# A change to a kernel

A Trainium2 kernel in Tile for eight cores. Each change is traced through the code before it is run; then its result is given, and at the end why.

## The inputs

From the reference program:

~~~python
kernel_name = 'mk_sandwich_d1_jaxref_r4_043234'
_drawn_inputs = setup_float32
def setup_float32(seed: int=0):
    np.random.seed(seed)
    _w = jnp.asarray
    def _L0_attn_setup():
        import jax, jax.numpy as jnp
        import numpy as np
        D_MODEL = 256
        N_HEADS = 32
        HEAD_DIM = D_MODEL // N_HEADS
        EPS = 1e-05
        key = jax.random.key(0)
        ks = jax.random.split(key, 6)
        B, S = (2, 512)
        scale = 1.0 / np.sqrt(D_MODEL)
        return {'x': jax.random.normal(ks[0], (B, S, D_MODEL), dtype=jnp.float32), 'Wqkv_w': jax.random.normal(ks[1], (3 * D_MODEL, D_MODEL), dtype=jnp.float32) * scale, 'Wqkv_b': jax.random.normal(ks[2], (3 * D_MODEL,), dtype=jnp.float32) * 0.01, 'gn_w': jnp.ones((D_MODEL,), dtype=jnp.float32), 'gn_b': jnp.zeros((D_MODEL,), dtype=jnp.float32), 'out_w': jax.random.normal(ks[3], (D_MODEL, D_MODEL), dtype=jnp.float32) * scale, 'out_b': jax.random.normal(ks[4], (D_MODEL,), dtype=jnp.float32) * 0.01}
    _L0_attn_in = _L0_attn_setup()
    def _L0_ffn_setup():
        import jax, jax.numpy as jnp
        import numpy as np
        TOP_K = 2
        def _ffn(x, gw, uw, dw):
            return jax.nn.silu(x @ gw.T) * (x @ uw.T) @ dw.T
        key = jax.random.key(0)
        ks = jax.random.split(key, 8)
        w = lambda k, shape: jax.random.normal(k, shape, jnp.float32) * 0.02
        return dict(x=jax.random.normal(ks[0], (4, 512, 256), jnp.float32), gate_w=w(ks[1], (8, 256)), expert_gate=w(ks[2], (8, 704, 256)), expert_up=w(ks[3], (8, 704, 256)), expert_down=w(ks[4], (8, 256, 704)), shared_gate=w(ks[5], (704, 256)), shared_up=w(ks[6], (704, 256)), shared_down=w(ks[7], (256, 704)))
    _L0_ffn_in = _L0_ffn_setup()
    _d = {'L0_attn_x': _L0_attn_in['x'], 'L0_attn_Wqkv_w': _L0_attn_in['Wqkv_w'], 'L0_attn_Wqkv_b': _L0_attn_in['Wqkv_b'], 'L0_attn_gn_w': _L0_attn_in['gn_w'], 'L0_attn_gn_b': _L0_attn_in['gn_b'], 'L0_attn_out_w': _L0_attn_in['out_w'], 'L0_attn_out_b': _L0_attn_in['out_b'], 'L0_ffn_gate_w': _L0_ffn_in['gate_w'], 'L0_ffn_expert_gate': _L0_ffn_in['expert_gate'], 'L0_ffn_expert_up': _L0_ffn_in['expert_up'], 'L0_ffn_expert_down': _L0_ffn_in['expert_down'], 'L0_ffn_shared_gate': _L0_ffn_in['shared_gate'], 'L0_ffn_shared_up': _L0_ffn_in['shared_up'], 'L0_ffn_shared_down': _L0_ffn_in['shared_down']}
    _x0 = _d['L0_attn_x']
    _d['L0_attn_x'] = jax.random.normal(jax.random.fold_in(jax.random.key(0), 1), (8, 512, 256), dtype=_x0.dtype)
    del _x0
    return _d
def setup_float32(seed=0):
    import zlib
    import numpy as np
    out = dict(_drawn_inputs(seed))
    spreads = {'L0_attn_gn_w': (1.0, 0.2), 'L0_attn_gn_b': (0.0, 0.1)}
    factors = {}
    for name, (base, spread) in spreads.items():
        noise = np.random.default_rng([zlib.crc32(name.encode()), seed]).standard_normal(out[name].shape)
        drawn = base * np.exp(spread * noise) if base else spread * noise
        out[name] = jnp.asarray(drawn.astype(out[name].dtype))
    for name, factor in factors.items():
        out[name] = (out[name] * factor).astype(out[name].dtype)
    return out
def setup_inputs():
    return {k: jnp.asarray(v).astype(jnp.bfloat16) for k, v in setup_float32(0).items()}
~~~

## The kernel

This version passes the check below.

~~~python
from concourse import mybir
import concourse.bass as bass
from concourse.libnrt import PhysicalAddress, get_dma_mask_from_physical, logical_to_physical_core_id
F32 = mybir.dt.float32
F16 = mybir.dt.float16
BF = mybir.dt.bfloat16
ALU = mybir.AluOpType
AF = mybir.ActivationFunctionType
AX = mybir.AxisListType
ENG = mybir.EngineType
NE = 8
R1 = 32
R2 = 64
HB = 2 * R1
C = 2 * HB + R2
NS = 4
FT = 6
EPS = 1e-5
def input_shard_spec():
    return {"L0_attn_x": (("core_a", "core_b", "hbm"), None, None)}
def kernel(tc, ins, outs):
    nc = tc.nc
    out = outs[0]
    x = ins["L0_attn_x"]
    G8 = [list(range(8))]
    V, S, PE, GP, SP = nc.vector, nc.scalar, nc.tensor, nc.gpsimd, nc.sync
    with tc.sbuf_pool(name="cst", bufs=1) as cst, tc.sbuf_pool(name="wrk", bufs=1) as wrk, \
            tc.sbuf_pool(name="rot", bufs=2) as rot, tc.psum_pool(name="ps", bufs=4) as ps:
        def bank(dt=F32, n=512, name="b", tag="b"):
            return ps.tile([128, n], dt, name=name, tag=tag)
        xs = wrk.tile([128, 4, 256], BF, name="xs")
        for i, q in ((0, SP), (1, S)):
            q.dma_start(out=xs[:, 2 * i:2 * i + 2, :],
                        in_=x[0, 256 * i:256 * i + 256, :].rearrange("(n p) d -> p n d", p=128))
        wqkvT = cst.tile([128, 2, 768], BF, name="wqkvT")
        SP.dma_start_transpose(out=wqkvT[:], in_=ins["L0_attn_Wqkv_w"][:, :])
        bkv = cst.tile([1, 512], BF, name="bkv")
        SP.dma_start(out=bkv[:], in_=ins["L0_attn_Wqkv_b"][256:768].unsqueeze(0))
        bkvb = cst.tile([128, 512], BF, name="bkvb")
        SP.dma_start(out=bkvb[:], in_=ins["L0_attn_Wqkv_b"][256:768].unsqueeze(0).broadcast_to([128, 512]))
        bq = cst.tile([128, 2], BF, name="bq")
        SP.dma_start(out=bq[:], in_=ins["L0_attn_Wqkv_b"][0:256].rearrange("(b p) -> p b", p=128),
                     allow_slow_non_contiguous=True)
        woT = cst.tile([128, 2, 256], BF, name="woT")
        SP.dma_start_transpose(out=woT[:], in_=ins["L0_attn_out_w"][:, :])
        wgus = cst.tile([128, 2, 2, 704], BF, name="wgus")
        SP.dma_start_transpose(out=wgus[:, :, 0, :], in_=ins["L0_ffn_shared_gate"][:, :])
        SP.dma_start_transpose(out=wgus[:, :, 1, :], in_=ins["L0_ffn_shared_up"][:, :])
        wds = cst.tile([128, FT, 256], BF, name="wds")
        SP.dma_start_transpose(out=wds[:, 0:5, :], in_=ins["L0_ffn_shared_down"][:, 0:640])
        SP.dma_start_transpose(out=wds[:, 5:6, :], in_=ins["L0_ffn_shared_down"][:, 576:704])
        eg = ins["L0_ffn_expert_gate"][:, :, :].rearrange("e f d -> (e f) d")
        eu = ins["L0_ffn_expert_up"][:, :, :].rearrange("e f d -> (e f) d")
        ed = ins["L0_ffn_expert_down"][:, :, :].rearrange("e d f -> (e d) f")
        wgu = cst.tile([128, 2, 2, NE * 704], BF, name="wgu")
        wd = cst.tile([128, 5, NE * 256], BF, name="wd")
        wdl = cst.tile([128, 1, NE * 256], BF, name="wdl")
        for q in range(4):
            t = slice(1408 * q, 1408 * q + 1408)
            SP.dma_start_transpose(out=wgu[:, :, 0, t], in_=eg[t, :])
            SP.dma_start_transpose(out=wgu[:, :, 1, t], in_=eu[t, :])
            if q == 0:
                SP.dma_start_transpose(out=wdl[:], in_=ed[:, 576:704])
            SP.dma_start_transpose(out=wd[:, :, 512 * q:512 * q + 512], in_=ed[512 * q:512 * q + 512, 0:640])
        zer = cst.tile([128, 512], BF, name="zer")
        V.memset(zer[:], 0.0)
        junk = cst.tile([128, 4], F32, name="junk")
        epst = cst.tile([128, 1], F32, name="epst")
        V.memset(epst[:], EPS)
        S.activation(junk[:, 0:1], epst[:], AF.Sqrt)
        nhalf = cst.tile([128, 2], F32, name="nhalf")
        V.memset(nhalf[:], -0.5)
        one1 = cst.tile([1, 128], BF, name="one1")
        V.memset(one1[:], 1.0)
        warm = bank(name="warm")
        for _ in range(9):
            PE.matmul(warm[:], lhsT=zer[:, 0:128], rhs=zer[:], start=True, stop=True)
        idn = cst.tile([128, 128], F16, name="idn")
        GP.memset(idn[:], 0.0)
        GP.affine_select(out=idn[:], in_=idn[:], compare_op=ALU.not_equal, fill=1.0, base=0,
                         pattern=[[-1, 128]], channel_multiplier=1)
        idb = cst.tile([128, 128], BF, name="idb")
        GP.tensor_copy(idb[:], idn[:])
        bd = cst.tile([128, 16, 8], F32, name="bd")
        GP.memset(bd[:], 0.125)
        GP.affine_select(out=bd[:], in_=bd[:], compare_op=ALU.is_ge, fill=0.0, base=0,
                         pattern=[[-8, 16], [0, 8]], channel_multiplier=1)
        GP.affine_select(out=bd[:], in_=bd[:], compare_op=ALU.is_ge, fill=0.0, base=7,
                         pattern=[[8, 16], [0, 8]], channel_multiplier=-1)
        bdf = bd[:].rearrange("p a b -> p (a b)")
        bm = cst.tile([128, 128], F32, name="bm")
        GP.tensor_scalar(bm[:], bdf, 8.0, None, ALU.mult)
        ones = cst.tile([128, 128], F16, name="ones")
        GP.memset(ones[:], 1.0)
        tri = cst.tile([128, 128], F16, name="tri")
        GP.affine_select(out=tri[:], in_=ones[:], compare_op=ALU.is_ge, fill=0.0, base=0,
                         pattern=[[1, 128]], channel_multiplier=-1)
        iot = cst.tile([128, R2, 32], F16, name="iot")
        GP.iota(iot[:], pattern=[[1, R2], [0, 32]], base=1, channel_multiplier=0, allow_small_or_imprecise_dtypes=True)
        io8 = cst.tile([128, 8], F32, name="io8")
        GP.iota(io8[:], pattern=[[1, 8]], base=0, channel_multiplier=0, allow_small_or_imprecise_dtypes=True)
        gnw = cst.tile([128, 2], BF, name="gnw")
        gnb = cst.tile([128, 2], BF, name="gnb")
        for t, src in ((gnw, ins["L0_attn_gn_w"][:]), (gnb, ins["L0_attn_gn_b"][:])):
            GP.dma_start(out=t[:], in_=src.rearrange("(b p) -> p b", p=128), allow_slow_non_contiguous=True)
        ob = cst.tile([1, 256], BF, name="ob")
        GP.dma_start(out=ob[:], in_=ins["L0_attn_out_b"][:].unsqueeze(0))
        gw8 = cst.tile([8, 256], BF, name="gw8")
        GP.dma_start(out=gw8[:], in_=ins["L0_ffn_gate_w"][:, :])
        hs = wrk.tile([128, FT, 512], BF, name="hs")
        GP.memset(hs[0:64, 5, :], 0.0)
        hC, hA = [], []
        for e in range(4):
            for l, n, nm in ((hC, C, "hC"), (hA, C - HB, "hA")):
                t = wrk.tile([128, FT, n], BF, name=nm + str(e))
                GP.memset(t[0:64, 5, :], 0.0)
                l.append(t)
        hB = wrk.tile([128, FT, 2, NE - NS, R1], BF, name="hB")
        GP.memset(hB[0:64, 5], 0.0)
        def after(first, then, why):
            tc.add_manual_dep(first.ins, then.ins.name, mybir.DependencyInfo(
                mybir.DependencyClass.NoSync, mybir.DependencyReason.DATA), reason=why)
        wmix = cst.tile([128, NE, 2, 128], BF, name="wmix")
        wmixs = cst.tile([128, 2, 128], BF, name="wmixs")
        def mix(e, behind=None):
            a, off, t = (wgus, 0, wmixs[:]) if e == NE else (wgu, 704 * e, wmix[:, e])
            ins_ = GP.tensor_copy(t.rearrange("p k (g f) -> p k g f", g=2), a[:, :, :, off + 640:off + 704])
            if behind is not None:
                after(ins_, behind, "pool order")
        last = {}
        def ln_stats(src, i, st, mv):
            last["bn"] = V.bn_stats(st[:, i, :], src)
            return V.bn_aggr(mv[:, i, :], st[:, i, :])
        def rstd_of(mv, rs):
            S.activation(rs, mv, AF.Sqrt, bias=epst[:])
            V.reciprocal(rs, rs)
        def rstd_pool(mv, rs):
            GP.tensor_scalar(rs, mv, EPS, None, ALU.add)
            return GP.tensor_tensor(rs, rs, nhalf[:, 0:mv.shape[1]], ALU.pow)
        def half(i):
            return slice(2 * i, 2 * i + 2)
        def transposed(dst, src, hh, evac):
            tr_ = []
            p = bank(F16, 1024, "pT")
            pv = p[:, 0:512].rearrange("p (k t) -> p k t", k=2)
            for i in range(2):
                for k in range(2):
                    tr_.append(PE.transpose(pv[:, k, 128 * i:128 * i + 128],
                                            src[:, 2 * hh + i, 128 * k:128 * k + 128], idn[:]))
            evac(dst[:, :, 256 * hh:256 * hh + 256], pv)
            return tr_
        st1 = wrk.tile([128, 4, 6], F32, name="st1")
        mv1 = wrk.tile([128, 4, 2], F32, name="mv1")
        rs1 = wrk.tile([128, 4], F32, name="rs1")
        xn = wrk.tile([128, 4, 256], F16, name="xn")
        xnT = wrk.tile([128, 2, 512], F16, name="xnT")
        for hh in range(2):
            for i in range(2 * hh, 2 * hh + 2):
                ln_stats(xs[:, i, :], i, st1, mv1)
                rstd_of(mv1[:, i, 1:2], rs1[:, i:i + 1])
                V.tensor_scalar(xn[:, i, :], xs[:, i, :], mv1[:, i, 0:1], rs1[:, i:i + 1], ALU.subtract, ALU.mult)
            tr = transposed(xnT, xn, hh, V.tensor_copy if hh else S.copy)[-1]
        kv = wrk.tile([128, 4, 512], BF, name="kv")
        for i in range(4):
            p = bank(tag="f")
            if i % 2:
                after(PE.matmul(p[:], lhsT=one1[:], rhs=bkv[:], start=True, stop=False), tr, "bias behind the transposes")
            for k in range(2):
                PE.matmul(p[:], lhsT=xnT[:, k, 128 * i:128 * i + 128], rhs=wqkvT[:, k, 256:768],
                          start=(k == 0 and i % 2 == 0), stop=(k == 1))
            if i % 2:
                S.copy(kv[:, i, :], p[:])
            else:
                V.tensor_tensor(kv[:, i, :], p[:], bkvb[:], ALU.add)
        qT = wrk.tile([128, 2, 512], BF, name="qT")
        for b in range(2):
            p = bank()
            for k in range(2):
                PE.matmul(p[:], lhsT=wqkvT[:, k, 128 * b:128 * b + 128], rhs=xnT[:, k, :],
                          start=(k == 0), stop=(k == 1))
            S.activation(qT[:, b, :], p[:], AF.Identity, bias=bq[:, b:b + 1])
        M = wrk.tile([128, 2, 128], BF, name="M")
        for b in range(2):
            p = bank()
            for i in range(4):
                PE.matmul(p[:, 0:128], lhsT=kv[:, i, 128 * b:128 * b + 128],
                          rhs=kv[:, i, 256 + 128 * b:256 + 128 * b + 128], start=(i == 0), stop=(i == 3))
            V.tensor_tensor(M[:, b, :], p[:, 0:128], bm[:], ALU.mult)
        st2 = wrk.tile([128, 2, 6], F32, name="st2")
        mv2 = wrk.tile([128, 2, 3], F32, name="mv2")
        gn = wrk.tile([128, 2, 3], F32, name="gn")
        gv = wrk.tile([128, 2], F32, name="gv")
        gsc = wrk.tile([128, 2], F32, name="gsc")
        gbi = wrk.tile([128, 2], F32, name="gbi")
        pc = []
        for b in range(2):
            p = bank(name="ctx", tag="f")
            PE.matmul(p[:], lhsT=M[:, b, :], rhs=qT[:, b, :], start=True, stop=True)
            pc.append(p)
        po = [bank(name="po") for _ in range(4)]
        for p in po:
            PE.matmul(p[:, 0:256], lhsT=one1[:], rhs=ob[:], start=True, stop=False)
        pg = bank(name="pgn", tag="f")
        for b in range(2):
            V.bn_stats(st2[:, b, :], pc[b][:])
            V.bn_aggr(mv2[:, b, 0:2], st2[:, b, :])
            V.scalar_tensor_tensor(mv2[:, b, 1:2], mv2[:, b, 0:1], mv2[:, b, 0:1], mv2[:, b, 1:2], ALU.mult, ALU.add)
            GP.tensor_scalar(mv2[:, b, 2:3], mv2[:, b, 0:1], -1.0, None, ALU.mult)
        PE.matmul(pg[:, 0:6], lhsT=bdf, rhs=mv2[:].rearrange("p b c -> p (b c)"), start=True, stop=True)
        V.tensor_copy(gn[:].rearrange("p b c -> p (b c)"), pg[:, 0:6])
        for b in range(2):
            c = slice(b, b + 1)
            V.scalar_tensor_tensor(gv[:, c], gn[:, b, 0:1], gn[:, b, 2:3], gn[:, b, 1:2], ALU.mult, ALU.add)
        V.tensor_scalar(gv[:], gv[:], 0.0, None, ALU.max)
        rstd_of(gv[:], gv[:])
        V.tensor_tensor(gsc[:], gv[:], gnw[:], ALU.mult)
        for b in range(2):
            c = slice(b, b + 1)
            V.scalar_tensor_tensor(gbi[:, c], gn[:, b, 2:3], gsc[:, c], gnb[:, c], ALU.mult, ALU.add)
        gT = wrk.tile([128, 2, 512], F16, name="gT")
        for hh in range(2):
            t = slice(256 * hh, 256 * hh + 256)
            S.activation(gT[:, 0, t], pc[0][:, t], AF.Identity, bias=gbi[:, 0:1], scale=gsc[:, 0:1])
            V.tensor_scalar(gT[:, 1, t], pc[1][:, t], gsc[:, 1:2], gbi[:, 1:2], ALU.mult, ALU.add)
        st3 = wrk.tile([128, 4, 6], F32, name="st3")
        mv3 = wrk.tile([128, 4, 2], F32, name="mv3")
        rs3 = wrk.tile([128, 4], F32, name="rs3")
        x1 = wrk.tile([128, 4, 256], F32, name="x1")
        st4 = wrk.tile([128, 4, 6], F32, name="st4")
        mv4 = wrk.tile([128, 4, 2], F32, name="mv4")
        rs4 = wrk.tile([128, 4], F32, name="rs4")
        x2 = wrk.tile([128, 4, 256], F16, name="x2")
        for i in range(4):
            p = po[i]
            for b in range(2):
                PE.matmul(p[:, 0:256], lhsT=gT[:, b, 128 * i:128 * i + 128], rhs=woT[:, b, :],
                          start=False, stop=(b == 1))
        x2T = wrk.tile([128, 2, 512], F16, name="x2T")
        big = wrk.tile([128, 256], F32, name="big")
        bigq = wrk.tile([128, 256], BF, name="bigq")
        warm3 = bank(name="warm3", tag="f")
        sm3 = wrk.tile([128, 4], F32, name="sm3")
        nm3 = wrk.tile([128, 4], F32, name="nm3")
        for hh in range(2):
            for i in range(2 * hh, 2 * hh + 2):
                c = slice(i, i + 1)
                if hh == 0:
                    ln_stats(po[i][:, 0:256], i, st3, mv3)
                    act = S.activation(rs3[:, c], mv3[:, i, 1:2], AF.Sqrt, bias=epst[:])
                    V.reciprocal(rs3[:, c], rs3[:, c])
                else:
                    after(S.activation(big[:], po[i][:, 0:256], AF.Identity, accum_out=sm3[:, c]), act,
                          "second half behind the first on the scalar engine")
                    GP.tensor_scalar(nm3[:, c], sm3[:, c], -1.0 / 4096, None, ALU.mult)
                    S.activation(bigq[:] if i == 2 else big[:], po[i][:, 0:256], AF.Square, bias=nm3[:, c], scale=1.0 / 16,
                                 accum_out=mv3[:, i, 1:2])
                    rstd_pool(mv3[:, i, 1:2], rs3[:, c])
                    if i == 2:
                        for _ in range(11):
                            PE.matmul(warm3[:, 0:256], lhsT=bigq[:, 0:128], rhs=bigq[:], start=True, stop=True)
                ins_ = V.scalar_tensor_tensor(x1[:, i, :], po[i][:, 0:256], rs3[:, c], xs[:, i, :], ALU.mult, ALU.add)
                if hh:
                    after(ins_, dve, "second half behind the first on the vector engine")
                agg = ln_stats(x1[:, i, :], i, st4, mv4)
                if hh == 0:
                    sq4 = S.activation(rs4[:, c], mv4[:, i, 1:2], AF.Sqrt, bias=epst[:])
                    V.reciprocal(rs4[:, c], rs4[:, c])
                else:
                    pow4 = rstd_pool(mv4[:, i, 1:2], rs4[:, c])
                for j in (i,) if hh == 0 else (2, 3) if i == 3 else ():
                    ins_ = V.tensor_scalar(x2[:, j, :], x1[:, j, :], mv4[:, j, 0:1], rs4[:, j:j + 1],
                                           ALU.subtract, ALU.mult)
                    if hh:
                        after(ins_, agg, "statistics first")
            dve = ins_
            tr2 = transposed(x2T, x2, hh, V.tensor_copy)
        GP.tensor_scalar(mv3[:, 2:4, 0], nm3[:, 2:4], -16.0, None, ALU.mult)
        silu0 = S.activation(junk[:, 1:2], epst[:], AF.Silu)
        after(silu0, sq4, "one table switch")
        gT8 = cst.tile([128, 2, 8], BF, name="gT8")
        pgt = bank(BF, 1024, "pgt")
        for k in range(2):
            PE.transpose(pgt[:, 8 * k:8 * k + 8], gw8[:, 128 * k:128 * k + 128], idb[0:8, 0:8])
        V.tensor_copy(gT8[:].rearrange("p a b -> p (a b)"), pgt[:, 0:16])
        pl = bank(name="pl")
        for i in range(4):
            for k in range(2):
                PE.matmul(pl[:, 8 * i:8 * i + 8], lhsT=x2T[:, k, 128 * i:128 * i + 128], rhs=gT8[:, k, :],
                          start=(k == 0), stop=(k == 1))
        lg = wrk.tile([128, 4, 8], F32, name="lg")
        V.tensor_copy(lg[:].rearrange("p a b -> p (a b)"), pl[:, 0:32])
        mx = wrk.tile([128, 4, 8], F32, name="mx")
        mi = wrk.tile([128, 4, 8], mybir.dt.uint32, name="mi")
        for i in range(4):
            V.max(mx[:, i, :], lg[:, i, :])
            V.max_index(mi[:, i, :], mx[:, i, :], lg[:, i, :])
        mif = wrk.tile([128, 4, 2], F32, name="mif")
        V.tensor_copy(mif[:], mi[:, :, 0:2])
        mk = wrk.tile([128, 4, 8], F16, name="mk")
        mk2 = wrk.tile([128, 4, 8], F16, name="mk2")
        i8b = io8[:].unsqueeze(1).broadcast_to([128, 4, 8])
        V.tensor_tensor(mk[:], i8b, mif[:, :, 0:1].broadcast_to([128, 4, 8]), ALU.is_equal)
        V.tensor_tensor(mk2[:], i8b, mif[:, :, 1:2].broadcast_to([128, 4, 8]), ALU.is_equal)
        V.tensor_tensor(mk[:], mk[:], mk2[:], ALU.add)
        pr = bank(name="pr")
        prv = pr[:, 0:32].rearrange("p (a b) -> p a b", a=4)
        PE.matmul(prv, lhsT=tri[:], rhs=mk[:], start=True, stop=True)
        rm = wrk.tile([128, 4, 8], F16, name="rm")
        V.tensor_tensor(rm[:], prv, mk[:], ALU.mult)
        mo = wrk.tile([128, 4, 8], F16, name="mo")
        V.tensor_scalar(mo[:], rm[:], R1 + 0.5, None, ALU.is_gt)
        pr2 = bank(name="pr2")
        pv2 = pr2[:, 0:32].rearrange("p (a b) -> p a b", a=4)
        PE.matmul(pv2, lhsT=tri[:], rhs=mo[:], start=True, stop=False)
        for j in range(3):
            PE.matmul(pv2[:, j + 1:4, :], lhsT=ones[:], rhs=mo[:, j:j + 1, :].broadcast_to([128, 3 - j, 8]),
                      start=False, stop=(j == 2))
        P1 = wrk.tile([128, R1, 4, NE], F16, name="P1")
        V.tensor_tensor(P1[:].rearrange("p r i e -> p r (i e)"), iot[:, 0:R1, :],
                        rm[:].rearrange("p i e -> p (i e)").unsqueeze(1).broadcast_to([128, R1, 32]), ALU.is_equal)
        pm = wrk.tile([128, 4, 8], F16, name="pm")
        V.tensor_tensor(pm[:], pv2, mo[:], ALU.mult)
        P2 = wrk.tile([128, R2, 4, NE], F16, name="P2")
        p2_built = V.tensor_tensor(P2[:].rearrange("p r i e -> p r (i e)"), iot[:],
                        pm[:].rearrange("p i e -> p (i e)").unsqueeze(1).broadcast_to([128, R2, 32]), ALU.is_equal)
        full = wrk.tile([128, 1], mybir.dt.int32, name="full")
        V.tensor_reduce(full[96:128, :], pv2[96:128, 3, :], AX.X, ALU.max)
        f5 = wrk.tile([128, 4, 256], F32, name="f5")
        drop = wrk.tile([128, 4, 8], F32, name="drop")
        xg = wrk.tile([128, 2, 3, NE, HB], F16, name="xg")
        def dispatch1(hh):
            for k in range(2):
                p = bank()
                for j in range(2):
                    i = 2 * hh + j
                    PE.matmul(p[:, 256 * j:256 * j + 256].rearrange("p (r e) -> p r e", e=NE),
                              lhsT=x2[:, i, 128 * k:128 * k + 128], rhs=P1[:, :, i, :], start=True, stop=True)
                (S.copy if k else V.tensor_copy)(xg[:, k, 1 - hh].rearrange("p e s -> p s e"),
                                                 p[:].rearrange("p (s e) -> p s e", e=NE))
        dispatch1(0)
        dispatch1(1)
        for k in range(2):
            p = bank()
            for i in range(4):
                PE.matmul(p[:].rearrange("p (r e) -> p r e", e=NE), lhsT=x2[:, i, 128 * k:128 * k + 128],
                          rhs=P2[:, :, i, :], start=(i == 0), stop=(i == 3))
            (S.copy if k else V.tensor_copy)(xg[:, k, 2].rearrange("p e r -> p r e"),
                                             p[:].rearrange("p (r e) -> p r e", e=NE))
        pool_last = [None]
        loaded = {}
        def behind_load(ins_, eng):
            if eng in loaded:
                after(ins_, loaded.pop(eng), "the count is loaded early")
            return ins_
        def gate_up(a, off, mx_, xk, n, h, pool_mult=False, ordered=True, tag="f"):
            per = 512 // n
            def mm(o, k, g, j):
                behind_load(PE.matmul(shaped(o), lhsT=a[:, k, g, off + 128 * j:off + 128 * j + 128], rhs=xk(k),
                                      start=(k == 0), stop=(k == 1)), ENG.PE)
            def shaped(o):
                return o if len(xk(0).shape) == 2 else o.rearrange("p (a b) -> p a b", b=HB)
            def mixed(o):
                for k in range(2):
                    last["mm"] = PE.matmul(shaped(o), lhsT=mx_[:, k, :], rhs=xk(k), start=(k == 0), stop=(k == 1))
            groups = [list(range(j, min(j + per, 5))) for j in range(0, 5, per)]
            for js in groups:
                m = len(js)
                pgp, pup = bank(name="pg", tag=tag), bank(name="pu", tag=tag)
                for g, pp in ((0, pgp), (1, pup)):
                    for jj, j in enumerate(js):
                        for k in range(2):
                            mm(pp[:, jj * n:jj * n + n], k, g, j)
                tail = m < per
                if tail:
                    mixed(pgp[:, m * n:m * n + n])
                w = (m + tail) * n
                sl = rot.tile([128, 512], BF, name="sl", bufs=3) if ordered else kv[:, js[0] % 4]
                act_ = S.activation(sl[:, 0:w], pgp[:, 0:w], AF.Silu)
                behind_load(act_, ENG.Activation)
                last["silu"] = act_
                if ordered:
                    after(act_, silu0, "one table switch")
                up, mult = pup, V.tensor_tensor
                if pool_mult:
                    up, mult = rot.tile([128, 512], BF, name="su", bufs=3), GP.tensor_tensor
                    S.copy(up[:, 0:m * n], pup[:, 0:m * n])
                pool_last[0] = mult(h[:, js[0]:js[0] + m, :], sl[:, 0:m * n].rearrange("p (a b) -> p a b", a=m),
                     up[:, 0:m * n].rearrange("p (a b) -> p a b", a=m), ALU.mult)
                if pool_mult:
                    after(pool_last[0], pow4, "pool order")
                else:
                    behind_load(pool_last[0], ENG.DVE)
                if tail:
                    last["mult"] = V.tensor_tensor(h[64:128, 5, :], sl[0:64, m * n:w], pgp[64:128, m * n:w], ALU.mult)
        def wdown(e, f):
            return wdl[:, 0, 256 * e:256 * e + 256] if f == 5 else wd[:, f, 256 * e:256 * e + 256]
        ysh = wrk.tile([128, 4, 256], BF, name="ysh")
        mix(NE)
        for hh in range(2):
            t = slice(256 * hh, 256 * hh + 256)
            gate_up(wgus, 0, wmixs, lambda k: x2T[:, k, t], 256, hs[:, :, t], True)
            if hh == 0:
                for t_ in tr2:
                    after(t_, last["mm"], "the first half's matmuls first")
            if hh == 1:
                mix(0, pool_last[0])
                mix(1, pool_last[0])
                mix(2, pool_last[0])
                mix(3, pool_last[0])
        def down_shared(i):
            p = bank()
            for f in range(FT):
                PE.matmul(p[:, 0:256], lhsT=hs[:, f, 128 * i:128 * i + 128], rhs=wds[:, f, :],
                          start=(f == 0), stop=(f == FT - 1))
            return p[:, 0:256]
        for i in range(4):
            (S.copy if i % 2 else V.tensor_copy)(ysh[:, i, :], down_shared(i))
        ex = wrk.tile([128, 4, 8], F32, name="ex")
        en = wrk.tile([128, 4, 8], F32, name="en")
        V.tensor_tensor(ex[:], lg[:], mx[:, :, 0:1].broadcast_to([128, 4, 8]), ALU.subtract)
        S.activation(ex[:], ex[:], AF.Tanh, scale=0.5)
        V.tensor_scalar(en[:], ex[:], -1.0, 1.0, ALU.mult, ALU.add)
        V.reciprocal(en[:], en[:])
        V.tensor_scalar(ex[:], ex[:], 1.0, None, ALU.add)
        V.tensor_tensor(ex[:], ex[:], en[:], ALU.mult)
        Z = wrk.tile([128, 4], F32, name="Z")
        Z2 = wrk.tile([128, 4], F32, name="Z2")
        V.tensor_reduce(Z[:], ex[:], AX.X, ALU.add)
        V.tensor_tensor(ex[:], ex[:], mk[:], ALU.mult)
        V.tensor_reduce(Z2[:], ex[:], AX.X, ALU.add)
        V.scalar_tensor_tensor(Z2[:], Z[:], 1e-20, Z2[:], ALU.mult, ALU.add)
        V.reciprocal(Z2[:], Z2[:])
        w = wrk.tile([128, 4, 8], F16, name="w")
        V.tensor_tensor(w[:], ex[:], Z2[:].unsqueeze(2).broadcast_to([128, 4, 8]), ALU.mult)
        Wz = wrk.tile([128, 4, NE - NS, R1], F16, name="Wz")
        W1 = wrk.tile([128, NS, 4, R1], F16, name="W1")
        W2 = wrk.tile([128, 4, NE, R2], F16, name="W2")
        T1 = wrk.tile([128, NS, 128], F16, name="T1")
        Tz = wrk.tile([128, 4, 128], F16, name="Tz")
        T2 = wrk.tile([128, 16, 128], F16, name="T2")
        for i in range(4):
            for o, es in ((W1[:, :, (i + 2) % 4, :], slice(0, NS)), (Wz[:, i], slice(NS, NE))):
                ins_ = GP.tensor_tensor(o, P1[:, :, i, es].rearrange("p r e -> p e r"),
                                        w[:, i, es].unsqueeze(2).broadcast_to([128, es.stop - es.start, R1]), ALU.mult)
        mix(4, ins_)
        mix(5, ins_)
        SP.dma_start_transpose(out=T1[:], in_=W1[:].rearrange("p e i r -> p (e i r)"))
        SP.dma_start_transpose(out=Tz[:], in_=Wz[:].rearrange("p i e r -> p (i e r)"))
        for hh in range(2):
            t = slice(2 * hh, 2 * hh + 2)
            ins_ = GP.tensor_tensor(W2[:, t], P2[:, :, t, :].rearrange("p r i e -> p i e r"),
                                    w[:, t, :].unsqueeze(3).broadcast_to([128, 2, NE, R2]), ALU.mult)
            if hh == 0:
                mix(6, ins_)
                mix(7, ins_)
        SP.dma_start_transpose(out=T2[:], in_=W2[:].rearrange("p i e r -> p (i e r)"))
        y1 = wrk.tile([128, NS // 2, 512], BF, name="y1")
        y2 = wrk.tile([128, NS // 2, 256], BF, name="y2")
        yA = wrk.tile([128, 4, 256], BF, name="yA")
        yP = wrk.tile([128, (NE - NS) // 2, 256], BF, name="yP")
        def down(q, h, c0, n, y, evac, tag="b"):
            p = bank(tag=tag)
            for b in range(n):
                for f in range(FT):
                    for r in range(2):
                        PE.matmul(p[64 * r:64 * r + 64, 256 * b:256 * b + 256],
                                  lhsT=h[(2 * q + r) % 4][:, f, c0 + 64 * b:c0 + 64 * b + 64],
                                  rhs=wdown(2 * q + r, f), start=(f == 0), stop=(f == FT - 1))
            evac(y, p[:, 0:256 * n])
        def down1(q):
            p = bank()
            for r in range(2):
                for f in range(FT):
                    PE.matmul(p[:, 256 * r:256 * r + 256], lhsT=hC[2 * q + r][:, f, 0:128], rhs=wdown(2 * q + r, f),
                              start=(f == 0), stop=(f == FT - 1))
            S.copy(y1[:, q, :], p[:])
            down(q, hC, 128, 1, y2[:, q, :], V.tensor_copy)
        def ffn(e, segs, n, h):
            gate_up(wgu, 704 * e, wmix[:, e], lambda k: xg[:, k, segs, e, :], n, h[e % 4])
        def dropped_tokens(count):
            with tc.If(count > R2, preferred_fallthrough_block=True):
                V.tensor_scalar(drop[:], pm[:], R2 + 0.5, None, ALU.is_gt)
                V.tensor_tensor(drop[:], drop[:], w[:], ALU.mult)
                V.tensor_copy(f5[:], ysh[:])
                with tc.For_i(0, NE, 1) as e:
                    V.tensor_copy(wgus[:], wgu[:, :, :, bass.ds(e * 704, 704)])
                    V.tensor_copy(wmixs[:], wmix[:, bass.ds(e, 1)].rearrange("p a k f -> p (a k) f"))
                    V.tensor_copy(wds[:, 0:5, :], wd[:, :, bass.ds(e * 256, 256)])
                    V.tensor_copy(wds[:, 5, :], wdl[:, 0, bass.ds(e * 256, 256)])
                    for hh in range(2):
                        t = slice(256 * hh, 256 * hh + 256)
                        gate_up(wgus, 0, wmixs, lambda k: x2T[:, k, t], 256, hs[:, :, t], ordered=False, tag="b")
                    for i in range(4):
                        V.scalar_tensor_tensor(f5[:, i, :], down_shared(i), drop[:, i, bass.ds(e, 1)], f5[:, i, :],
                                               ALU.mult, ALU.add)
                V.tensor_copy(ysh[:], f5[:])
        def second_pass(e):
            pgp, pup = bank(name="pg", tag="f"), bank(name="pu", tag="f")
            def mm(o, w_):
                for k in range(2):
                    PE.matmul(o, lhsT=w_(k), rhs=xg[:, k, 0, e, :], start=(k == 0), stop=(k == 1))
            for g, pp in ((0, pgp), (1, pup)):
                for f in range(5):
                    o = 704 * e + 128 * f
                    mm(pp[:, 64 * f:64 * f + 64], lambda k: wgu[:, k, g, o:o + 128])
                if g == 0:
                    mm(pp[:, 320:384], lambda k: wmix[:, e, k, :])
            sl = rot.tile([128, 512], BF, name="sl", bufs=3)
            last["silu"] = S.activation(sl[:, 0:384], pgp[:, 0:384], AF.Silu)
            V.tensor_tensor(hB[:, 0:5, :, e - NS, :], sl[:, 0:320].rearrange("p (a j r) -> p a j r", a=5, j=2),
                            pup[:, 0:320].rearrange("p (a j r) -> p a j r", a=5, j=2), ALU.mult)
            last["mult"] = V.tensor_tensor(hB[64:128, 5, :, e - NS, :],
                                           sl[0:64, 320:384].rearrange("p (j r) -> p j r", j=2),
                                           pgp[64:128, 320:384].rearrange("p (j r) -> p j r", j=2), ALU.mult)
        def down4(o, h):
            mms = []
            for f in range(FT):
                for e in range(4):
                    mms.append(PE.matmul(o[R1 * e:R1 * e + R1, :], lhsT=h(f, e), rhs=wdown(NS + e, f),
                              start=(f == 0), stop=(f == FT - 1), tile_position=(0, R1 * e)))
            return mms
        for e in range(NE):
            if e < NS:
                ffn(e, slice(0, 3), C, hC)
            else:
                ffn(e, slice(1, 3), C - HB, hA)
            if e == 0:
                loads, (count,) = nc.values_load_multi_w_load_instructions(
                    full[127:128, 0:1], skip_runtime_bounds_check_because="it is only compared")
                for ld in loads:
                    loaded[ld.ins.engine] = ld
            if e in (2, 4):
                down1(e // 2 - 1)
            if e == NS - 1:
                dropped_tokens(count)
        p = bank(name="dA")
        for i in range(2):
            down4(p[:, 256 * i:256 * i + 256], lambda f, e: hA[e][:, f, R1 * i:R1 * i + R1])
        S.copy(yA[:, 0:2, :].rearrange("p i d -> p (i d)"), p[:])
        for q in range(2):
            down(2 + q, hA, HB, 1, yP[:, q, :], S.copy if q else V.tensor_copy, "f")
        st5 = wrk.tile([128, 4, 6], F32, name="st5")
        mv5 = wrk.tile([128, 4, 2], F32, name="mv5")
        rs5 = wrk.tile([128, 4], F32, name="rs5")
        c3 = wrk.tile([128, 4], F32, name="c3")
        after(V.tensor_tensor(c3[:], mv3[:, :, 0], rs3[:], ALU.mult), p2_built, "late")
        c5 = wrk.tile([128, 4], F32, name="c5")
        fin = wrk.tile([128, 4, 256], BF, name="fin")
        allf = wrk.tile([128, 4, 8, 256], BF, name="allf")
        comb = [bank(name="comb")[:, 0:256] for _ in range(4)]
        for i in range(4):
            PE.matmul(comb[i], lhsT=idb[:], rhs=ysh[:, i, :], start=True, stop=False)
        for q in range(NS // 2):
            for i in range(4):
                PE.matmul(comb[i], lhsT=T2[:, 4 * i + q, :], rhs=y2[:, q, :], start=False, stop=False)
        for e in range(NS):
            for i in range(4):
                g = slice(32 * ((i + 2) % 4), 32 * ((i + 2) % 4) + 32)
                PE.matmul(comb[i], lhsT=T1[g, e, :], rhs=y1[g, e // 2, 256 * (e % 2):256 * (e % 2) + 256],
                          start=False, stop=False)
        def combine(tiles):
            for i in tiles:
                p = comb[i]
                for q in range(2):
                    PE.matmul(p, lhsT=T2[:, 4 * i + 2 + q, :], rhs=yP[:, q, :], start=False, stop=False)
                PE.matmul(p, lhsT=Tz[:, i, :], rhs=yA[:, i, :], start=False, stop=True)
                ln_stats(p, i, st5, mv5)
        def finish(i):
            c = slice(i, i + 1)
            S.activation(rs5[:, c], mv5[:, i, 1:2], AF.Sqrt, bias=epst[:])
            V.reciprocal(rs5[:, c], rs5[:, c])
            ins_ = V.tensor_scalar(f5[:, i, :], comb[i], mv5[:, i, 0:1], rs5[:, c], ALU.subtract, ALU.mult)
            V.tensor_tensor(fin[:, i, :], f5[:, i, :], x1[:, i, :], ALU.add)
            return ins_
        for i in range(2, 4):
            GP.tensor_scalar(x1[:, i, :], x1[:, i, :], c3[:, i:i + 1], None, ALU.subtract)
        combine((0, 1))
        rstd_pool(mv5[:, 0:2, 1], rs5[:, 0:2])
        for n in range(4):
            second_pass(NS + n)
            if n == 0:
                h = slice(0, 2)
                after(V.tensor_tensor(c5[:, h], mv5[:, h, 0], rs5[:, h], ALU.mult), last["mult"], "the pass first")
                V.scalar_tensor_tensor(c5[:, h], c5[:, h], -1.0, c3[:, h], ALU.mult, ALU.subtract)
            elif n < 3:
                i = n - 1
                c = slice(i, i + 1)
                after(S.activation(f5[:, i, :], comb[i], AF.Identity, bias=c5[:, c], scale=rs5[:, c]),
                      last["silu"], "the pass first")
                if i == 0:
                    after(V.tensor_tensor(fin[:, i, :], f5[:, i, :], x1[:, i, :], ALU.add), last["mult"], "the pass first")
            else:
                after(V.tensor_tensor(fin[:, 1, :], f5[:, 1, :], x1[:, 1, :], ALU.add), last["mult"], "the pass first")
        after(S.activation(junk[:, 2:3], epst[:], AF.Sqrt), last["silu"], "one table switch")
        for j in range(2):
            p = bank(name="dB", tag="f")
            mms = down4(p[:, 0:256], lambda f, e: hB[:, f, j, e, :])
            if j:
                for m_ in mms:
                    after(m_, mms0[-1], "tile 2 first")
            mms0 = mms
            (S.copy if j else V.tensor_copy)(yA[:, 2 + j, :], p[:, 0:256])
            combine((2 + j,))
            if j:
                after(last["bn"], f5_2, "tile 2 first")
            f5_2 = finish(2 + j)
        shares = [allf[:, i] for i in range(4)]
        with tc.collective(replica_groups=G8, shared_outs=shares, sems=4) as cc:
            for arm in tc.SwitchCoreId([ENG.Pool, ENG.SP]):
                first = arm.logical - arm.logical % 8
                phys = [logical_to_physical_core_id(first + r, arm.node_id_4, trn_type="TRN2") for r in range(8)]
                me = arm.logical % 8
                if me == 0:
                    cc.wait_entry_barrier(synchronizes=shares)
                    total = sum(bin(get_dma_mask_from_physical(phys[r], phys[0])).count("1") for r in range(1, 8))
                    for i in range(4):
                        cc.wait_inc(cc.sems[i], total, acquire=[shares[i]])
                        SP.dma_start(out=out[0, 128 * i:128 * i + 128, :], in_=fin[:, i, :])
                        SP.dma_start(out=out[1:8, 128 * i:128 * i + 128, :].rearrange("r p d -> p r d"),
                                     in_=allf[:, i, 1:8])
                else:
                    pa = PhysicalAddress.from_phys(phys[0], node_id=arm.node_id_4)
                    for i in range(4):
                        cc.remote_dma(allf[:, i, me], fin[:, i, :], remote_sem=cc.sems[i], pid=pa.pnc,
                                      routing_id=pa.rid,
                                      dma_engine_mask=get_dma_mask_from_physical(phys[me], phys[0]))
~~~

## The check

Each version is built for the chip and then run in the instruction-level simulator with its race detector on. The run must end, and the outputs must be finite and agree with the reference within bounds. A version can fail by a data race, a semaphore race, a deadlock, NaN or inf, wrong values, a read of memory that it has not written, or a refusal by the build. The simulator fills memory that was never written with NaN and refuses most reads of bytes that still belong to an earlier tile. Tile gives a tile its slot at its first write; tiles of one tag take their slots in the order in which the code first writes them, while other ready work may be reordered; a deadlock over slots is found when the kernel is built.

## Change 1, to the kernel above

~~~diff
--- before.py
+++ after.py
@@ -273,7 +273,7 @@
                     if hh:
                         after(ins_, agg, "statistics first")
             dve = ins_
-            tr2 = transposed(x2T, x2, hh, V.tensor_copy)
+            tr2 = transposed(x2T, x2, hh, V.tensor_copy if hh else S.copy)
         GP.tensor_scalar(mv3[:, 2:4, 0], nm3[:, 2:4], -16.0, None, ALU.mult)
         silu0 = S.activation(junk[:, 1:2], epst[:], AF.Silu)
         after(silu0, sq4, "one table switch")
@@ -313,7 +313,7 @@
         pv2 = pr2[:, 0:32].rearrange("p (a b) -> p a b", a=4)
         PE.matmul(pv2, lhsT=tri[:], rhs=mo[:], start=True, stop=False)
         for j in range(3):
-            PE.matmul(pv2[:, j + 1:4, :], lhsT=ones[:], rhs=mo[:, j:j + 1, :].broadcast_to([128, 3 - j, 8]),
+            ranked = PE.matmul(pv2[:, j + 1:4, :], lhsT=ones[:], rhs=mo[:, j:j + 1, :].broadcast_to([128, 3 - j, 8]),
                       start=False, stop=(j == 2))
         P1 = wrk.tile([128, R1, 4, NE], F16, name="P1")
         V.tensor_tensor(P1[:].rearrange("p r i e -> p r (i e)"), iot[:, 0:R1, :],
@@ -328,13 +328,15 @@
         f5 = wrk.tile([128, 4, 256], F32, name="f5")
         drop = wrk.tile([128, 4, 8], F32, name="drop")
         xg = wrk.tile([128, 2, 3, NE, HB], F16, name="xg")
+        first_mm = []
         def dispatch1(hh):
             for k in range(2):
                 p = bank()
                 for j in range(2):
                     i = 2 * hh + j
-                    PE.matmul(p[:, 256 * j:256 * j + 256].rearrange("p (r e) -> p r e", e=NE),
-                              lhsT=x2[:, i, 128 * k:128 * k + 128], rhs=P1[:, :, i, :], start=True, stop=True)
+                    first_mm.append(PE.matmul(p[:, 256 * j:256 * j + 256].rearrange("p (r e) -> p r e", e=NE),
+                                              lhsT=x2[:, i, 128 * k:128 * k + 128], rhs=P1[:, :, i, :],
+                                              start=True, stop=True))
                 (S.copy if k else V.tensor_copy)(xg[:, k, 1 - hh].rearrange("p e s -> p s e"),
                                                  p[:].rearrange("p (s e) -> p s e", e=NE))
         dispatch1(0)
@@ -410,11 +412,17 @@
         def down_shared(i):
             p = bank()
             for f in range(FT):
-                PE.matmul(p[:, 0:256], lhsT=hs[:, f, 128 * i:128 * i + 128], rhs=wds[:, f, :],
-                          start=(f == 0), stop=(f == FT - 1))
+                last["down"] = PE.matmul(p[:, 0:256], lhsT=hs[:, f, 128 * i:128 * i + 128], rhs=wds[:, f, :],
+                                         start=(f == 0), stop=(f == FT - 1))
+                if f == 0:
+                    last["down0"] = last["down"]
             return p[:, 0:256]
         for i in range(4):
-            (S.copy if i % 2 else V.tensor_copy)(ysh[:, i, :], down_shared(i))
+            (V.tensor_copy if i % 2 else S.copy)(ysh[:, i, :], down_shared(i))
+            if i == 0:
+                after(last["down0"], ranked, "fills the wait for the one-hots")
+                for m_ in first_mm:
+                    after(m_, last["down"], "fills the wait for the one-hots")
         ex = wrk.tile([128, 4, 8], F32, name="ex")
         en = wrk.tile([128, 4, 8], F32, name="en")
         V.tensor_tensor(ex[:], lg[:], mx[:, :, 0:1].broadcast_to([128, 4, 8]), ALU.subtract)
~~~

### Trace

1. Diff in order.
   - Hunk 1: the evacuation of the first `pT` tile (tag "b") into `x2T[:, :, 0:256]` moves from VectorE to ScalarE.
   - Hunk 2: the name `ranked` is bound. After the loop it is the j=2 matmul into `pr2` (tag "b").
   - Hunk 3: a list `first_mm` collects the matmuls of `dispatch1`, which write tag "b" tiles and read `x2` and `P1`.
   - Hunk 4: `down_shared` records `last["down0"]` (f=0) and `last["down"]` (finally f=5), on a tag "b" tile. The engines of the `ysh` copies swap. For i=0, one edge runs `ranked` → `down0`, and further edges run `down` → each entry of `first_mm`.

2. Hunk 1: is `S.copy` legal on this operand? `pv` is an F16 view of a PSUM bank, and `dst` is an F16 tile in SBUF. ScalarE reads PSUM in any dtype at a multiple of its element size, and the output is in SBUF, so the 4-byte write rule does not apply. The bytes have the same writer count as before: `evac(dst[:, :, 256 * hh:256 * hh + 256], pv)` runs once per half. The readers of `x2T` take the tile as a normal dependency.

3. Hunk 1, neighbours on ScalarE. For hh=0 the copy waits for four transposes, which wait for `x2[:, 0:2]` from VectorE, which waits for the `rs4` square roots. In the code those activations stand in front of the copy.
   - Behind it come the hh=1 activations, pinned behind `act` only, so they may run before or after the copy.
   - `silu0` is pinned behind `sq4`, which precedes the copy's inputs anyway. Nothing that the copy waits for is pinned behind `silu0` or the copy, so no loop is made here.
   - A Copy sits in every table set, so running it on either side of `silu0` computes the same function.

4. Hunk 2: which matmul is `ranked`? The loop runs j=0, 1, 2 with widths 3, 2, 1, and the name ends on j=2, writing `pv2[:, 3:4, :]` with `stop` true. The operands are unchanged. It is a defined instruction by the time `after(last["down0"], ranked, ...)` uses it.

5. Hunk 3: how many entries are in `first_mm`? `dispatch1(0)` makes k=0,1 times j=0,1, which is four matmuls over two tiles. `dispatch1(1)` makes four more over two tiles. The list holds eight matmuls on four tiles, D0 to D3. Each tile has two of them, in columns 0:256 and 256:512. The first matmul of each tile is its first write, and all eight are in the list.

6. Hunk 4: what is recorded? For i=0, `p = bank()` takes the default `tag="b"`. f=0 sets both names, and f=1..5 overwrite `last["down"]`. On return `last["down0"]` is the f=0 matmul, the first write of this tile (call it Y0), and `last["down"]` is f=5. The i==0 block runs at once, before i=1 overwrites the names. Later calls inside `dropped_tokens` overwrite the entries, but nobody reads them afterwards.

7. The `ysh` copies: i=0 and 2 go to ScalarE, i=1 and 3 to VectorE. They read fp32 PSUM and write bf16 in SBUF, legal on both. Each output row block is still written exactly once, so this part of the hunk is harmless.

8. Do the data needs of Y0 permit it to run before D0? It reads `hs[:, f, 0:128]`, written by the shared `gate_up` of hh=0 (and the memset of row block 5), and `wds`. That `gate_up` uses `tag="f"` tiles and `x2T`. It needs neither `P1` nor `xg`. By data alone the move is possible. `x2T` and `hs` do not come from the dispatch.

9. Do the slots of tag "b" permit it? The pool is `bufs=4`. The code order of tag "b" first writes near here is:
   - `po` ×4, `pT` (hh=0), `pT` (hh=1), `pgt`, `pl`, `pr`, `pr2`;
   - D0, D1 (`dispatch1(0)`), D2, D3 (`dispatch1(1)`);
   - two tiles E0, E1 for the `P2` dispatch, whose `bank()` is also tag "b";
   - then Y0, Y1, Y2, Y3 from `down_shared`.

   The shared `gate_up` between E1 and Y0 is called with its default `tag="f"` and takes no "b" slot. Y0 is thus the seventh tile after `pr2`, with D0 to D3 and E0, E1 in front of it.

10. Tiles of one tag are first written in the order of the code. So Y0's first write, which is `down0`, has to come after the first write of D0, and after D1, D2, D3, E0 and E1 as well. The new edges say `after(m_, last["down"], ...)` for every m_ in `first_mm`, so D0's first write has to come after Y0's f=5 matmul, which accumulates into Y0 after `down0`. Put together: D0 first write → Y0 f=0 (tag order) → Y0 f=5 (same tile) → D0 first write (manual edge). That is a closed loop.

11. Could the scheduler escape by taking Y0 early, since "other ready work may be reordered"? The freedom is for work that is not the first write of a later tile in the same tag. `down0` is exactly such a first write, so it stands behind D0 in the queue for "b" slots. A free slot does not help: the block is the order, not the count, and D0 cannot take its turn because its edge waits on Y0.

12. Does the kernel already hold a similar edge that works, which would weaken step 10? `after(t_, last["mm"], ...)` puts the hh=1 transposes, on `pT` of tag "b", behind a `gate_up` matmul that stands later in the code. That matmul writes a tag "f" tile. The earlier "f" tiles (`pc`, `pgn`, `warm3` among them) do not wait on the hh=1 transposes, so the two tags progress apart. The new edge differs because both of its ends are in tag "b".

13. Remaining place: `ranked` → `down0`. `ranked` is on `pr2`, earlier in tag "b" than Y0, so this edge agrees with the code order and adds no loop.

14. Weighing. The operands are legal, the names are defined, and the bytes have their writers. One fault remains, and it holds on every schedule: D0 to D3 must be first written before Y0 by the tag's order, and the new edges require Y0's f=5 matmul to come before any of them. The scheduler should find no instruction for the "b" tag that can go ahead and should stop while the kernel is built, reporting a deadlock over slots, before any value is computed.

Verdict before the run: it deadlocks (chance of passing: 4 in 100).

### Result

The version deadlocked.

~~~text
concourse.bass_interp.DeadlockException: Deadlock detected!
Core 0, ins I-477, InstMatmult from kernel.py::337 deadlocked waiting for instruction I-604, InstMatmult from kernel.py::415 to start in instruction I-477
Core 0, ins I-478, InstMatmult from kernel.py::337 deadlocked waiting for instruction I-604, InstMatmult from kernel.py::415 to start in instruction I-478
Core 0, ins I-478, InstMatmult from kernel.py::337 deadlocked waiting for instruction I-477, InstMatmult from kernel.py::337 to start in instruction I-478
Core 0, ins I-479, InstTensorCopy from kernel.py::340 deadlocked waiting for instruction I-477, InstMatmult from kernel.py::337 to complete in instruction I-479
Core 0, ins I-479, InstTensorCopy from kernel.py::340 deadlocked waiting for instruction I-478, InstMatmult from kernel.py::337 to complete in instruction I-479
Core 0, ins I-481, InstMatmult from kernel.py::337 deadlocked waiting for instruction I-477, InstMatmult from kernel.py::337 to start in instruction I-481
Core 0, ins I-482, InstMatmult from kernel.py::337 deadlocked waiting for instruction I-481, InstMatmult from concourse/kernel
~~~

## Trying a fix

Step 10 found this loop: `I-477` and `I-478` (line 337) are `dispatch1` matmuls, and `I-604` (line 415), likely the f=5 matmul, is in `down_shared`. The message is cut before `I-604`'s own wait. A repair must take only the early tile out of tag "b".

~~~diff
--- before.py
+++ after.py
@@ -410,6 +410,6 @@
                 mix(2, pool_last[0])
                 mix(3, pool_last[0])
-        def down_shared(i):
-            p = bank()
+        def down_shared(i, tag="b"):
+            p = bank(tag=tag)
             for f in range(FT):
                 last["down"] = PE.matmul(p[:, 0:256], lhsT=hs[:, f, 128 * i:128 * i + 128], rhs=wds[:, f, :],
@@ -419,5 +419,5 @@
             return p[:, 0:256]
         for i in range(4):
-            (V.tensor_copy if i % 2 else S.copy)(ysh[:, i, :], down_shared(i))
+            (V.tensor_copy if i % 2 else S.copy)(ysh[:, i, :], down_shared(i, "b" if i else "f"))
             if i == 0:
                 after(last["down0"], ranked, "fills the wait for the one-hots")
~~~

In tag "f" the early tile follows the twelve shared `gate_up` tiles and precedes those of `ffn(0, ...)`. Neither the twelve nor their evacuations need `P1` or `xg`, so the edges to `first_mm` close no loop. PSUM stays at four slots per tag. The risk is a hidden wait through the "f" slots or the three `sl` and `su` buffers; the pool multiplies that free those wait only for `pow4` and their own inputs, so it looks small. Chance of passing: 88 in 100.

The patched version passed the check.

The pass confirms that tag "f" opens the loop with all nine edges kept; nothing ran on a chip. The fault is cured, with more order than needed: `dispatch1` now also follows the first writes of all twelve shared `gate_up` tiles, though the early tile reads only what the first six produce. "A repair must take only the early tile out" is false: writing it ahead of `dispatch1` would open the same loop, if the first half's shared `gate_up`, whose `hs` it reads, is written ahead as well. VectorE's tail multiply also reads `sl`. The engine swaps were not tested alone.

## Why change 1 failed

The rule that decides is printed in the check: tiles of one tag are first written in the order in which the code writes them. An edge against that order closes a loop, whichever slots are free. The kernel above has the same tile order but none of these edges, so nothing opposes it. By the check's text a deadlock over slots is found when the kernel is built, so nothing reaches a chip.

The trace in hindsight. Step 10 decided it, on the seventh-place count of step 9, and step 11 rightly made the order and not the number of free slots the obstacle. The patched version bears this out: it keeps every edge and changes only the tag of the early tile, which step 12 had pointed to by noting that two tags progress apart. It also keeps the ScalarE evacuation and the swapped copy engines, in agreement with steps 2, 3 and 7.

To carry over. When a manual edge makes an earlier-written matmul wait for a later-written one, check whether the waiting one is the first write of its tile and the awaited one writes a later tile of the same pool tag. If so, the edge opposes the tag's order, even where the awaited one is not itself a first write (here it is f=5, which needs f=0). The later tile can then be moved ahead in the code together with the work that it reads, or into another tag whose earlier tiles do not wait for the held matmul; or the edge can be dropped. A waiting matmul that is not a first write closes a loop too where the later tile cannot get a slot until the tile it writes is released.
